# First full version of a fused two-layer kernel: GroupNorm plus 3×3 local attention, then GroupNorm plus modulated deformable convolution, in raw Bass with hand-built semaphore queues

A Trainium2 kernel in raw Bass, reviewed for correctness before it was run.

## The reference

~~~python
import numpy as np
import jax
import jax.numpy as jnp
def _softmax(x, axis=-1):
    return jax.nn.softmax(x, axis=axis)
def _gelu(x):
    return jax.nn.gelu(x, approximate=True)
def _silu(x):
    return jax.nn.silu(x)
def _sigmoid(x):
    return jax.nn.sigmoid(x)
def _layernorm(x, axis=-1, eps=1e-5):
    m = jnp.mean(x, axis=axis, keepdims=True)
    v = jnp.var(x, axis=axis, keepdims=True)
    return (x - m) / jnp.sqrt(v + eps)
def _scatter_add(tgt, idx, src, axis=0):
    return tgt.at[idx].add(src)
def _segment_sum(src, seg, n):
    return jax.ops.segment_sum(src, seg, n)
kernel_name = 'mk_conv_preact_d2_conv_nchw256_38b39b'
def setup_inputs(seed: int = 0):
    np.random.seed(seed)
    _w = jnp.asarray
    def _rec_inputs():
        import jax
        import jax.numpy as jnp
        _gk = jax.random.key(seed)
        x = 7.22e-05 + 1 * jax.random.normal(jax.random.fold_in(_gk, 1), (8, 256, 64, 64), jnp.float32)
        return x
    x = _rec_inputs()
    def _L0_conv_setup():
        import jax, jax.numpy as jnp
        import numpy as np
        H_HEADS = 4
        KSIZE = 3
        K2 = KSIZE * KSIZE
        PAD = KSIZE // 2
        def _extract_patches(t, k, pad):
            B, C, H, W = t.shape
            tp = jnp.pad(t, ((0, 0), (0, 0), (pad, pad), (pad, pad)))
            pats = [tp[:, :, i:i + H, j:j + W] for i in range(k) for j in range(k)]
            return jnp.stack(pats, axis=2)
        key = jax.random.key(seed)
        ks = jax.random.split(key, 6)
        C = 256
        x = jax.random.normal(ks[0], (8, C, 64, 64), dtype=jnp.float32)
        w_qkv = jax.random.normal(ks[1], (3 * C, C), dtype=jnp.float32) * 0.02
        w_kg = jax.random.normal(ks[2], (H_HEADS * K2, 3 * C // H_HEADS), dtype=jnp.float32) * 0.02
        b_kg = jnp.zeros((H_HEADS * K2,), dtype=jnp.float32)
        alpha = jnp.float32(0.5)
        beta = jnp.float32(0.5)
        w_proj = jax.random.normal(ks[3], (C, C), dtype=jnp.float32) * 0.02
        return {'x': x, 'w_qkv': w_qkv, 'w_kg': w_kg, 'b_kg': b_kg, 'alpha': alpha, 'beta': beta, 'w_proj': w_proj}
    _L0_conv_all = _L0_conv_setup()
    _L0_conv_in = {k: v for k, v in _L0_conv_all.items() if k in ('w_qkv', 'w_kg', 'b_kg', 'alpha', 'beta', 'w_proj', )}
    del _L0_conv_all
    def _L1_conv_setup():
        import jax, jax.numpy as jnp
        import numpy as np
        K = 3
        PAD = 1
        STRIDE = 1
        def _modulated_dcn(x, w_off, b_off, w):
            B, C, H, W = x.shape
            KK = K * K
            om = jax.lax.conv_general_dilated(x, w_off, (STRIDE, STRIDE), [(PAD, PAD), (PAD, PAD)], dimension_numbers=('NCHW', 'OIHW', 'NCHW')) + b_off[None, :, None, None]
            Ho, Wo = (om.shape[2], om.shape[3])
            off = om[:, :2 * KK].reshape(B, KK, 2, Ho, Wo)
            mask = jax.nn.sigmoid(om[:, 2 * KK:3 * KK])
            ky, kx = jnp.meshgrid(jnp.arange(K), jnp.arange(K), indexing='ij')
            base_y = (jnp.arange(Ho) * STRIDE - PAD)[:, None]
            base_x = (jnp.arange(Wo) * STRIDE - PAD)[None, :]
            py = base_y[None, None] + ky.reshape(KK)[None, :, None, None] + off[:, :, 0]
            px = base_x[None, None] + kx.reshape(KK)[None, :, None, None] + off[:, :, 1]
            y0f = jnp.floor(py)
            x0f = jnp.floor(px)
            ly = py - y0f
            lx = px - x0f
            y0 = y0f.astype(jnp.int32)
            x0 = x0f.astype(jnp.int32)
            xf = x.reshape(B, C, H * W)
            def samp(yi, xi):
                valid = ((yi >= 0) & (yi < H) & (xi >= 0) & (xi < W)).astype(x.dtype)
                idx = jnp.clip(yi, 0, H - 1) * W + jnp.clip(xi, 0, W - 1)
                v = jnp.take_along_axis(xf, idx.reshape(B, 1, -1), axis=2)
                return v.reshape(B, C, KK, Ho, Wo) * valid[:, None]
            v = samp(y0, x0) * ((1 - ly) * (1 - lx))[:, None] + samp(y0, x0 + 1) * ((1 - ly) * lx)[:, None] + samp(y0 + 1, x0) * (ly * (1 - lx))[:, None] + samp(y0 + 1, x0 + 1) * (ly * lx)[:, None]
            v = v * mask[:, None]
            return jnp.einsum('bckhw,ock->bohw', v, w.reshape(w.shape[0], C, KK))
        key = jax.random.key(seed)
        k0, k1, k2 = jax.random.split(key, 3)
        B, C, H, W = (4, 256, 64, 64)
        Cout = 256
        x = jax.random.normal(k0, (B, C, H, W), jnp.float32)
        w_off = jax.random.normal(k1, (27, C, K, K), jnp.float32) * 0.01
        b_off = jnp.zeros((27,), jnp.float32)
        w = jax.random.normal(k2, (Cout, C, K, K), jnp.float32) * 0.05
        return {'x': x, 'w_off': w_off, 'b_off': b_off, 'w': w}
    _L1_conv_all = _L1_conv_setup()
    _L1_conv_in = {k: v for k, v in _L1_conv_all.items() if k in ('w_off', 'b_off', 'w', )}
    del _L1_conv_all
    return {
        "x": x,
        "L0_conv_w_qkv": _L0_conv_in["w_qkv"],
        "L0_conv_w_kg": _L0_conv_in["w_kg"],
        "L0_conv_b_kg": _L0_conv_in["b_kg"],
        "L0_conv_alpha": _L0_conv_in["alpha"],
        "L0_conv_beta": _L0_conv_in["beta"],
        "L0_conv_w_proj": _L0_conv_in["w_proj"],
        "L1_conv_w_off": _L1_conv_in["w_off"],
        "L1_conv_b_off": _L1_conv_in["b_off"],
        "L1_conv_w": _L1_conv_in["w"],
    }
def reference(x, L0_conv_w_qkv, L0_conv_w_kg, L0_conv_b_kg, L0_conv_alpha, L0_conv_beta, L0_conv_w_proj, L1_conv_w_off, L1_conv_b_off, L1_conv_w):
    import jax
    import jax.numpy as jnp
    def _L0_conv_ref(x, w_qkv, w_kg, b_kg, alpha, beta, w_proj):
        import jax, jax.numpy as jnp
        import numpy as np
        H_HEADS = 4
        KSIZE = 3
        K2 = KSIZE * KSIZE
        PAD = KSIZE // 2
        def _extract_patches(t, k, pad):
            B, C, H, W = t.shape
            tp = jnp.pad(t, ((0, 0), (0, 0), (pad, pad), (pad, pad)))
            pats = [tp[:, :, i:i + H, j:j + W] for i in range(k) for j in range(k)]
            return jnp.stack(pats, axis=2)
        B, C, H, W = x.shape
        h, d, k2 = (H_HEADS, C // H_HEADS, K2)
        L = H * W
        qkv = jnp.einsum('oc,bchw->bohw', w_qkv, x)
        q, k_, v = jnp.split(qkv, 3, axis=1)
        q_flat = q.reshape(B, h, d, L)
        k_patch = _extract_patches(k_, KSIZE, PAD).reshape(B, h, d, k2, L)
        v_patch = _extract_patches(v, KSIZE, PAD).reshape(B, h, d, k2, L)
        logits = jnp.einsum('bhdl,bhdkl->bhkl', q_flat, k_patch)
        attn = jax.nn.softmax(logits, axis=2)
        attn_out = jnp.einsum('bhkl,bhdkl->bhdl', attn, v_patch).reshape(B, C, H, W)
        cat = qkv.reshape(B, h, 3 * C // h, L)
        w_kg_g = w_kg.reshape(h, k2, 3 * C // h)
        kernel = jnp.einsum('hkc,bhcl->bhkl', w_kg_g, cat) + b_kg.reshape(1, h, k2, 1)
        conv_out = jnp.einsum('bhkl,bhdkl->bhdl', kernel, v_patch).reshape(B, C, H, W)
        out = alpha * conv_out + beta * attn_out
        out = jnp.einsum('oc,bchw->bohw', w_proj, out)
        return out
    def _L1_conv_ref(x, w_off, b_off, w):
        import jax, jax.numpy as jnp
        import numpy as np
        K = 3
        PAD = 1
        STRIDE = 1
        def _modulated_dcn(x, w_off, b_off, w):
            B, C, H, W = x.shape
            KK = K * K
            om = jax.lax.conv_general_dilated(x, w_off, (STRIDE, STRIDE), [(PAD, PAD), (PAD, PAD)], dimension_numbers=('NCHW', 'OIHW', 'NCHW')) + b_off[None, :, None, None]
            Ho, Wo = (om.shape[2], om.shape[3])
            off = om[:, :2 * KK].reshape(B, KK, 2, Ho, Wo)
            mask = jax.nn.sigmoid(om[:, 2 * KK:3 * KK])
            ky, kx = jnp.meshgrid(jnp.arange(K), jnp.arange(K), indexing='ij')
            base_y = (jnp.arange(Ho) * STRIDE - PAD)[:, None]
            base_x = (jnp.arange(Wo) * STRIDE - PAD)[None, :]
            py = base_y[None, None] + ky.reshape(KK)[None, :, None, None] + off[:, :, 0]
            px = base_x[None, None] + kx.reshape(KK)[None, :, None, None] + off[:, :, 1]
            y0f = jnp.floor(py)
            x0f = jnp.floor(px)
            ly = py - y0f
            lx = px - x0f
            y0 = y0f.astype(jnp.int32)
            x0 = x0f.astype(jnp.int32)
            xf = x.reshape(B, C, H * W)
            def samp(yi, xi):
                valid = ((yi >= 0) & (yi < H) & (xi >= 0) & (xi < W)).astype(x.dtype)
                idx = jnp.clip(yi, 0, H - 1) * W + jnp.clip(xi, 0, W - 1)
                v = jnp.take_along_axis(xf, idx.reshape(B, 1, -1), axis=2)
                return v.reshape(B, C, KK, Ho, Wo) * valid[:, None]
            v = samp(y0, x0) * ((1 - ly) * (1 - lx))[:, None] + samp(y0, x0 + 1) * ((1 - ly) * lx)[:, None] + samp(y0 + 1, x0) * (ly * (1 - lx))[:, None] + samp(y0 + 1, x0 + 1) * (ly * lx)[:, None]
            v = v * mask[:, None]
            return jnp.einsum('bckhw,ock->bohw', v, w.reshape(w.shape[0], C, KK))
        return _modulated_dcn(x, w_off, b_off, w)
    def _gn(v, G=32, eps=1e-5):
        B_, C_, H_, W_ = v.shape
        g = v.reshape(B_, G, C_ // G, H_, W_)
        m = jnp.mean(g, axis=(2, 3, 4), keepdims=True)
        s = jnp.var(g, axis=(2, 3, 4), keepdims=True)
        return ((g - m) / jnp.sqrt(s + eps)).reshape(v.shape)
    def _ln_c(v, eps=1e-6):
        m = jnp.mean(v, axis=1, keepdims=True)
        s = jnp.var(v, axis=1, keepdims=True)
        return (v - m) / jnp.sqrt(s + eps)
    def _ln_t(v, eps=1e-5):
        m = jnp.mean(v, axis=-1, keepdims=True)
        s = jnp.var(v, axis=-1, keepdims=True)
        return (v - m) / jnp.sqrt(s + eps)
    def _to_tokens(v):
        B_, C_, H_, W_ = v.shape
        return v.reshape(B_, C_, H_ * W_).transpose(0, 2, 1)
    def _from_tokens(t, like):
        B_, C_, H_, W_ = like.shape
        return t.transpose(0, 2, 1).reshape(B_, C_, H_, W_)
    x = x + _L0_conv_ref(_gn(x), L0_conv_w_qkv, L0_conv_w_kg, L0_conv_b_kg, L0_conv_alpha, L0_conv_beta, L0_conv_w_proj)
    x = x + _L1_conv_ref(_gn(x), L1_conv_w_off, L1_conv_b_off, L1_conv_w)
    return x
_drawn_inputs = setup_inputs
def setup_inputs(seed=0):
    import zlib
    import numpy as np
    out = dict(_drawn_inputs(seed))
    spreads = {'L0_conv_b_kg': (0.0, 0.361), 'L1_conv_b_off': (0.0, 0.1)}
    factors = {'L0_conv_w_kg': 3.348}
    for name, (base, spread) in spreads.items():
        noise = np.random.default_rng([zlib.crc32(name.encode()), seed]).standard_normal(out[name].shape)
        drawn = base * np.exp(spread * noise) if base else spread * noise
        out[name] = jnp.asarray(drawn.astype(out[name].dtype))
    for name, factor in factors.items():
        out[name] = (out[name] * factor).astype(out[name].dtype)
    return out
~~~

## The kernel

A first version; none has passed the check yet.

The kernel computes both residual layers for all eight images in fp32 on one core. Each engine gets an in-order program from `Queue`, which records explicit waits, and ring objects hand out PSUM banks. Layer one works in eight-row chunks with halo rows in three KV slots. Layer two writes normalised pixels to a DRAM table whose rows hold pixel (y, x) and (y+1, x), so one gather of 1024 floats brings all four bilinear corners. The front half of image b+1 is interleaved with the gather and contraction of image b.

~~~python
from contextlib import ExitStack
import concourse.bass as bass
from concourse import mybir
F32 = mybir.dt.float32
U32 = mybir.dt.uint32
I32 = mybir.dt.int32
ALU = mybir.AluOpType
ACT = mybir.ActivationFunctionType
AX = mybir.AxisListType
P = 128
C = 256
H = W = 64
L = H * W
CH = 512
NCH = L // CH
RO = 8
EW = W + 2
EH = H + 1
NE = EW * EH
NX = 12
NG = 6
NV = 4
class Queue:
    def __init__(self, sem):
        self.sem, self.n, self.prog = sem, 0, []
    def do(self, fn, *waits, sig=True):
        if sig:
            self.n += 1
        self.prog.append((waits, fn, (self.sem, 1) if sig else None))
        return (self.sem, self.n) if sig else None
    def dma(self, fn, slot, *waits):
        slot.n += 16
        self.prog.append((waits, fn, (slot.sem, 16)))
        return (slot.sem, slot.n)
    def run(self, eng):
        seen = {}
        for waits, fn, signal in self.prog:
            need = {}
            for w in waits:
                if w is not None:
                    need[w[0].name] = max(need.get(w[0].name, (0, None))[0], w[1]), w[0]
            for name, (value, sem) in need.items():
                if seen.get(name, 0) < value:
                    seen[name] = value
                    eng.wait_ge(sem, value)
            ins = fn(eng)
            if signal is not None:
                ins.then_inc(signal[0], signal[1])
class Slot:
    def __init__(self, sem):
        self.sem, self.n = sem, 0
class Ring:
    def __init__(self, items):
        self.items, self.i = items, 0
        self.free = [()] * len(items)
    def take(self):
        k = self.i % len(self.items)
        self.i += 1
        return k, self.items[k], self.free[k]
def build(nc, x, wqkv, wkg, bkg, alpha, beta, wproj, woff, boff, wconv,
          ident, g8, z64, bsel, selo, base, out):
    NB = x.shape[0]
    ctx = ExitStack()
    with ctx:
        def sb(name, shape, dt=F32):
            return ctx.enter_context(nc.sbuf_tensor(name, shape, dt))
        def sem(name):
            return ctx.enter_context(nc.semaphore(name))
        s_wqkv = sb("s_wqkv", [P, 2, 768])
        s_wkg = sb("s_wkg", [P, 6, 96])
        s_wproj = sb("s_wproj", [P, 2, C])
        s_woff = sb("s_woff", [P, 2, 9, 32])
        s_wconv = sb("s_wconv", [P, 2, 9, C])
        s_ident = sb("s_ident", [P, P])
        s_g8 = sb("s_g8", [P, P])
        s_z64 = sb("s_z64", [P, 64])
        s_bsel = sb("s_bsel", [96, 6, P])
        s_selo = sb("s_selo", [96, 27])
        s_base = sb("s_base", [P, 4, 18])
        s_ab = sb("s_ab", [P, 36])
        s_al = sb("s_al", [P, 2])
        s_bo = sb("s_bo", [P, 27])
        row = sb("row", [1, 72])
        X = [sb(f"X{i}", [P, 2, CH]) for i in range(NX)]
        XN = [sb(f"XN{i}", [P, 2, CH]) for i in range(2)]
        KV = [sb(f"KV{i}", [P, 2, 2, RO + 2, EW]) for i in range(3)]
        QB = [sb(f"QB{i}", [P, 2, CH]) for i in range(2)]
        PD = sb("PD", [P, 2, RO + 2, EW])
        Cpos = sb("Cpos", [P, 4, 96])
        G = [sb(f"G{i}", [P, 1024]) for i in range(NG)]
        V = [sb(f"V{i}", [P, C]) for i in range(NV)]
        VT = [sb(f"VT{i}", [P, CH]) for i in range(4)]
        IDX = [sb(f"IDX{i}", [P, 32 * 9], U32) for i in range(2)]
        WT = [sb(f"WT{i}", [P, 32 * 9, 4]) for i in range(2)]
        st1 = sb("st1", [P, 2, 8, 6])
        st2 = sb("st2", [P, 2, 8, 6])
        mv = sb("mv", [P, 2, 2])
        gnt = sb("gnt", [P, 4, 2])
        gn1 = [sb(f"gn1_{i}", [P, 2, 2]) for i in range(2)]
        gn2 = [sb(f"gn2_{i}", [P, 2, 2]) for i in range(2)]
        E = [sb(f"E{i}", [P, CH]) for i in range(3)]
        PR = [sb(f"PR{i}", [P, CH]) for i in range(2)]
        ACX = sb("ACX", [P, 6 * C])
        AC = ACX[:, 0:2 * CH].rearrange("p (h n) -> p h n", h=2)
        LS = sb("LS", [96, CH])
        KS = sb("KS", [96, CH])
        CT = LS
        sm = sb("sm", [P, 3, 16])
        SC = sb("SC", [P, 432])
        sd, se, sk = SC[:, 0:144], SC[:, 144:288], SC[:, 288:432]
        TT = ACX[0:88, :].rearrange("p (a c) -> p a c", c=C)
        OM = LS
        pp, pf, pg = [SC[:, i:i + 72].rearrange("p (t k) -> p t k", t=4) for i in (0, 72, 144)]
        pi = SC[:, 216:288].bitcast(I32).rearrange("p (t k) -> p t k", t=4)
        pm, pq, pix, pm0 = [SC[:, i:i + 36].rearrange("p (t k) -> p t k", t=4) for i in (288, 324, 360, 396)]
        ps = [ctx.enter_context(nc.psum_tensor(f"ps{i}", [P, CH], F32)) for i in range(8)]
        CV = ps[0:2]
        VTP = Ring(ps[2:4])
        BCP = Ring(ps[4:6])
        MMP = Ring(ps[6:8])
        T = [nc.dram_tensor(f"table{i}", [NE, 512], F32, kind="Internal").ap() for i in range(2)]
        pe = Queue(sem("pe"))
        dve = Queue(sem("dve"))
        act = Queue(sem("act"))
        pool = Queue(sem("pool"))
        sp = Queue(sem("sp"))
        d_w = [Slot(sem(f"d_w{i}")) for i in range(15)]
        d_zero = [Slot(sem(f"d_zero{i}")) for i in range(4)]
        d_x = [Slot(sem(f"d_x{i}")) for i in range(NX)]
        d_xs = [Slot(sem(f"d_xs{i}")) for i in range(2)]
        d_g = [Slot(sem(f"d_g{i}")) for i in range(NG)]
        d_t = [Slot(sem(f"d_t{i}")) for i in range(2)]
        d_o = [Slot(sem(f"d_o{i}")) for i in range(NX)]
        def load(k, dst, src):
            return sp.dma(lambda e: e.dma_start(dst, src), d_w[k])
        w_qkv = load(0, s_wqkv[:, :, :], wqkv.rearrange("(h p) o -> p h o", p=P))
        w_kg = load(1, s_wkg[:, :, :], wkg.rearrange("m p o -> p m o"))
        w_proj = load(2, s_wproj[:, :, :], wproj.rearrange("(h p) o -> p h o", p=P))
        w_off = load(3, s_woff[:, :, :, :], woff.rearrange("(h p) t o -> p h t o", p=P))
        w_conv = load(4, s_wconv[:, :, :, :], wconv.rearrange("(h p) t o -> p h t o", p=P))
        w_id = load(5, s_ident[:, :], ident)
        w_g8 = load(6, s_g8[:, :], g8)
        w_z64 = load(7, s_z64[:, :], z64)
        w_bsel = load(8, s_bsel[:, :, :], bsel)
        w_selo = load(9, s_selo[:, :], selo)
        w_base = load(10, s_base[:, :, :], base)
        w_r0 = load(11, row[0:1, 0:36], bkg)
        w_r1 = load(12, row[0:1, 36:63], boff)
        w_r2 = load(13, row[0:1, 63:64], alpha)
        w_r3 = load(14, row[0:1, 64:65], beta)
        b_ab = pool.do(lambda e: e.partition_broadcast(s_ab[:, :], row[0:1, 0:36]), w_r0)
        b_bo = pool.do(lambda e: e.partition_broadcast(s_bo[:, :], row[0:1, 36:63]), w_r1)
        b_al = pool.do(lambda e: e.partition_broadcast(s_al[:, :], row[0:1, 63:65]), w_r2, w_r3)
        m_pd = dve.do(lambda e: e.memset(PD[:, :, :, :], 0.0))
        m_kv = [dve.do(lambda e, i=i: e.memset(KV[i][:, :, :, :, :], 0.0)) for i in range(3)]
        m_cp = dve.do(lambda e: e.memset(Cpos[:, :, :], 0.0))
        m_z = dve.do(lambda e: e.memset(G[0][:, 0:512], 0.0))
        c_ab = dve.do(lambda e: e.tensor_scalar(s_ab[:, :], s_ab[:, :], s_al[:, 0:1], None, ALU.mult), b_ab, b_al)
        c_base = dve.do(lambda e: e.tensor_tensor(
            s_base[:, :, :], s_base[:, :, :], s_bo[:, 0:18].unsqueeze(1).broadcast_to([P, 4, 18]), ALU.add), w_base, b_bo)
        zeroed = []
        for i in range(2):
            for n, (dst, src) in enumerate([(T[i][0:EW, 0:C], G[0][0:EW, 0:C]),
                                            (T[i][(EH - 1) * EW:EH * EW, C:2 * C], G[0][0:EW, 0:C])]):
                zeroed.append(sp.dma(lambda e, dst=dst, src=src: e.dma_start(dst, src), d_zero[2 * i + n], m_z))
        x_in = {}
        x_free = [()] * NX
        gn1_ready, gn2_ready = {}, {}
        x1_done = {}
        table_ready, idx_ready = {}, {}
        gather_done = {}
        q_free = [(), ()]
        kv_free = [(), (), ()]
        kv_row = {}
        xn_free = [(), ()]
        pd_free = [()]
        g_free = [()] * NG
        vt_free = [()] * 4
        cv_free = [()]
        v_free = [()] * NV
        unit_of = {"g": 0}
        at = {"n": 0, "stored": 0}
        phase_free = {"a": (), "o": ()}
        lerp_done = {}
        def xv(b, c):
            k = (b * NCH + c) % NX
            return k, X[k]
        def load_x(b, c):
            k, t = xv(b, c)
            x_in[b, c] = sp.dma(lambda e: e.dma_start(
                t[:, :, :], x[b, :, :].rearrange("(h p) n -> p h n", p=P)[:, :, c * CH:(c + 1) * CH]),
                d_x[k], *x_free[k])
        def norm_finish(stats, last, dst, dst_free):
            m = [dve.do(lambda e, h=h: e.bn_aggr(mv[:, h, :], stats[:, h, :, :].rearrange("p a b -> p (a b)")), *last)
                 for h in range(2)]
            k, bank, free = MMP.take()
            p1 = pe.do(lambda e: e.matmul(bank[:, 0:2], s_g8[:, :], mv[:, :, 0], start=True, stop=True), *m, *free, w_g8)
            a = dve.do(lambda e: e.tensor_copy(dst[:, 0, :], bank[:, 0:2]), p1, *dst_free)
            b = dve.do(lambda e: e.tensor_tensor(gnt[:, 0, :], mv[:, :, 0], dst[:, 0, :], ALU.subtract), a)
            b = dve.do(lambda e: e.tensor_tensor(gnt[:, 1, :], gnt[:, 0, :], gnt[:, 0, :], ALU.mult), b)
            b = dve.do(lambda e: e.tensor_tensor(gnt[:, 2, :], gnt[:, 1, :], mv[:, :, 1], ALU.add), b)
            p2 = pe.do(lambda e: e.matmul(bank[:, 2:4], s_g8[:, :], gnt[:, 2, :], start=True, stop=True), b)
            b = dve.do(lambda e: e.tensor_scalar(gnt[:, 3, :], bank[:, 2:4], 1e-5, None, ALU.add), p2)
            MMP.free[k] = (b,)
            s = act.do(lambda e: e.activation(gnt[:, 1, :], gnt[:, 3, :], ACT.Sqrt), b)
            return dve.do(lambda e: e.reciprocal(dst[:, 1, :], gnt[:, 1, :]), s)
        def stats1(b):
            last = []
            for c in range(NCH):
                k = c % 2
                r = sp.dma(lambda e, k=k, c=c: e.dma_start(
                    XN[k][:, :, :], x[b, :, :].rearrange("(h p) n -> p h n", p=P)[:, :, c * CH:(c + 1) * CH]),
                    d_xs[k], *xn_free[k])
                last = [dve.do(lambda e, k=k, c=c, h=h: e.bn_stats(st1[:, h, c, :], XN[k][:, h, :]), r) for h in range(2)]
                xn_free[k] = tuple(last)
                yield
            gn1_ready[b] = norm_finish(st1, last, gn1[b % 2], ())
            yield
        def qkv(b, c):
            gi = b * NCH + c
            k, xt = xv(b, c)
            g = gn1[b % 2]
            n = c % 2
            nr = [dve.do(lambda e, h=h: e.tensor_scalar(
                XN[n][:, h, :], xt[:, h, :], g[:, 0, h:h + 1], g[:, 1, h:h + 1], ALU.subtract, ALU.mult),
                x_in[b, c], gn1_ready[b], *xn_free[n]) for h in range(2)]
            yield
            slot = KV[gi % 3]
            qs = QB[gi % 2]
            ev = []
            done = None
            if c == 0:
                kv_row[b, 0, "top"] = [dve.do(lambda e: e.memset(
                    slot[:, :, :, 0, :].rearrange("p a h w -> p (a h) w"), 0.0), *kv_free[gi % 3], m_kv[gi % 3])]
            if c == NCH - 1:
                kv_row[b, c, "bottom"] = [dve.do(lambda e: e.memset(
                    slot[:, :, :, RO + 1, :].rearrange("p a h w -> p (a h) w"), 0.0), *kv_free[gi % 3], m_kv[gi % 3])]
            up, down = [], []
            for m in range(6):
                j, bank, free = MMP.take()
                for h in range(2):
                    done = pe.do(lambda e, m=m, h=h, bank=bank: e.matmul(
                        bank[:, :], s_wqkv[:, h, m * P:(m + 1) * P], XN[n][:, h, :], start=(h == 0), stop=(h == 1)),
                        *nr, *free, w_qkv, sig=(h == 1))
                if m < 2:
                    a = act.do(lambda e, m=m, bank=bank: e.activation(qs[:, m, :], bank[:, :], ACT.Copy), done, *q_free[gi % 2])
                    ev.append(a)
                    MMP.free[j] = (a,)
                else:
                    kv, h = m // 2 - 1, m % 2
                    view = bank[:, :].rearrange("p (r w) -> p r w", w=W)
                    a = act.do(lambda e, kv=kv, h=h, view=view: e.activation(
                        slot[:, kv, h, 1:RO + 1, 1:W + 1], view, ACT.Copy), done, *kv_free[gi % 3], m_kv[gi % 3])
                    ev.append(a)
                    last = [a]
                    if c > 0:
                        a = act.do(lambda e, kv=kv, h=h, view=view: e.activation(
                            KV[(gi - 1) % 3][:, kv, h, RO + 1, 1:W + 1], view[:, 0, :], ACT.Copy),
                            done, *kv_free[(gi - 1) % 3])
                        up.append(a)
                        last.append(a)
                    if c < NCH - 1:
                        a = act.do(lambda e, kv=kv, h=h, view=view: e.activation(
                            KV[(gi + 1) % 3][:, kv, h, 0, 1:W + 1], view[:, RO - 1, :], ACT.Copy),
                            done, *kv_free[(gi + 1) % 3], m_kv[(gi + 1) % 3])
                        down.append(a)
                        last.append(a)
                    MMP.free[j] = tuple(last)
                yield
            xn_free[n] = (done,)
            kv_row[b, c, "own"] = ev
            if c > 0:
                kv_row[b, c - 1, "bottom"] = up
            if c < NCH - 1:
                kv_row[b, c + 1, "top"] = down
        def attend(b, c):
            gi = b * NCH + c
            slot = KV[gi % 3]
            qs = QB[gi % 2]
            own, top, bottom = kv_row[b, c, "own"], kv_row[b, c, "top"], kv_row[b, c, "bottom"]
            halo = [*top, *bottom]
            ready = [*own, *halo]
            vq = qs[:, :, :].rearrange("p h (r w) -> p h r w", w=W)
            er = Ring(E)
            er.free = list(phase_free["e"])
            jl, lbank, lfree = MMP.take()
            units = [(3 * g + j, g, j, h) for j in range(3) for h in range(2) for g in range(3)]
            e_last, l_last = None, None
            for n, (t, g, j, h) in enumerate(units):
                i, et, free = er.take()
                e_last = dve.do(lambda e, et=et, g=g, j=j, h=h: e.tensor_tensor(
                    et[:, :].rearrange("p (r w) -> p r w", w=W), vq[:, h, :, :],
                    slot[:, 0, h, g:g + RO, j:j + W], ALU.mult), *ready, *free, *phase_free["o"])
                off = 32 - (4 * j + 2 * h)
                l_last = pe.do(lambda e, et=et, g=g, off=off, j=j, h=h: e.matmul(
                    lbank[32 * g:32 * g + 32, :], s_z64[:, off:off + 32], et[:, :],
                    start=(j == 0 and h == 0), stop=(j == 2 and h == 1)), e_last, *lfree, w_z64)
                er.free[i] = (l_last,)
                if n % 6 == 5:
                    yield
            phase_free["e"] = er.free
            jk, kbank, kfree = MMP.take()
            cats = [qs[:, 0, :], qs[:, 1, :]] + [slot[:, kv, h, 1:RO + 1, 1:W + 1] for kv in range(2) for h in range(2)]
            for m in range(6):
                o = kbank[0:96, :] if m < 2 else kbank[0:96, :].rearrange("p (r w) -> p r w", w=W)
                k_last = pe.do(lambda e, m=m, o=o: e.matmul(o, s_wkg[:, m, :], cats[m], start=(m == 0), stop=(m == 5)),
                               *ready, *kfree, w_kg, sig=(m == 5))
            q_free[gi % 2] = (e_last, k_last)
            ls = act.do(lambda e: e.activation(LS[:, :], lbank[0:96, :], ACT.Copy), l_last, *phase_free["ls"], *phase_free["o"])
            MMP.free[jl] = (ls,)
            ks = act.do(lambda e: e.activation(KS[:, :], kbank[0:96, :], ACT.Copy), k_last, *phase_free["ks"])
            MMP.free[jk] = (ks,)
            yield
            jt, lt, free = MMP.take()
            for i in range(4):
                tl = pe.do(lambda e, i=i: e.transpose(lt[:, 96 * i:96 * i + 96], LS[:, P * i:P * i + P], s_ident[0:96, 0:96]),
                           ls, *free, w_id, sig=(i == 3))
            ju, kt, free = MMP.take()
            for i in range(4):
                tk = pe.do(lambda e, i=i: e.transpose(kt[:, 96 * i:96 * i + 96], KS[:, P * i:P * i + P], s_ident[0:96, 0:96]),
                           ks, *free, sig=(i == 3))
            phase_free["ks"] = (tk,)
            yield
            lv = lt[:, 0:384].rearrange("p (a c) -> p a c", c=32)[:, :, 0:12]
            kv_ = kt[:, 0:384].rearrange("p (a c) -> p a c", c=32)[:, :, 0:12]
            lr = lt[:, 0:384].rearrange("p (t g c) -> p t g c", t=4, g=3)[:, :, :, 0:12].rearrange(
                "p t g (j h) -> p t h g j", j=3)
            def full(ap16):
                return ap16.rearrange("p (t h) -> p t h", t=4)
            mx = dve.do(lambda e: e.tensor_reduce(full(sm[:, 0, :]), lr, AX.XY, ALU.max), tl)
            subs = []
            for t in range(4):
                subs.append(dve.do(lambda e, t=t: e.tensor_tensor(
                    sd[:, 36 * t:36 * t + 36].rearrange("p (g j h) -> p g j h", g=3, j=3),
                    lt[:, 96 * t:96 * t + 96].rearrange("p (g c) -> p g c", c=32)[:, :, 0:12].rearrange("p g (j h) -> p g j h", j=3),
                    sm[:, 0, 4 * t:4 * t + 4].unsqueeze(1).unsqueeze(1).broadcast_to([P, 3, 3, 4]), ALU.subtract), mx))
            kk = dve.do(lambda e: e.tensor_scalar(
                sk[:, :].rearrange("p (a c) -> p a c", c=12), kv_, s_al[:, 0:1], None, ALU.mult), tk, b_al)
            MMP.free[jt] = (subs[-1],)
            MMP.free[ju] = (kk,)
            ex = act.do(lambda e: e.activation(se[:, :], sd[:, :], ACT.Exp), subs[-1])
            kk = dve.do(lambda e: e.tensor_tensor(
                sk[:, :].rearrange("p (t c) -> p t c", t=4), sk[:, :].rearrange("p (t c) -> p t c", t=4),
                s_ab[:, :].unsqueeze(1).broadcast_to([P, 4, 36]), ALU.add), kk, c_ab)
            yield
            su = dve.do(lambda e: e.tensor_reduce(
                full(sm[:, 1, :]), se[:, :].rearrange("p (t a h) -> p t h a", t=4, h=4), AX.X, ALU.add), ex)
            su = dve.do(lambda e: e.reciprocal(sm[:, 2, :], sm[:, 1, :]), su)
            su = dve.do(lambda e: e.tensor_scalar(sm[:, 1, :], sm[:, 2, :], s_al[:, 1:2], None, ALU.mult), su)
            en = dve.do(lambda e: e.tensor_tensor(
                sd[:, :].rearrange("p (t a h) -> p t a h", t=4, h=4), se[:, :].rearrange("p (t a h) -> p t a h", t=4, h=4),
                full(sm[:, 1, :]).unsqueeze(2).broadcast_to([P, 4, 9, 4]), ALU.mult), su)
            cp = dve.do(lambda e: e.tensor_tensor(
                Cpos[:, :, :].rearrange("p t (g c) -> p (t g) c", c=32)[:, :, 0:12],
                sd[:, :].rearrange("p (a c) -> p a c", c=12), sk[:, :].rearrange("p (a c) -> p a c", c=12), ALU.add),
                en, kk, m_cp, *phase_free["cp"])
            yield
            jc, cb, free = MMP.take()
            for i in range(4):
                tc = pe.do(lambda e, i=i: e.transpose(cb[0:96, P * i:P * i + P], Cpos[:, i, :], s_ident[:, :]), cp, *free, sig=(i == 3))
            phase_free["cp"] = (tc,)
            ct = act.do(lambda e: e.activation(CT[:, :], cb[0:96, :], ACT.Copy), tc)
            MMP.free[jc] = (ct,)
            yield
            acc = [None, None]
            pr = Ring(PR)
            pr.free = list(phase_free["pr"])
            for n, (t, g, j, h) in enumerate(units):
                i, bank, free = BCP.take()
                bc = pe.do(lambda e, g=g, j=j, h=h, bank=bank: e.matmul(
                    bank[:, :], s_bsel[32 * g:32 * g + 32, 2 * j + h, :], CT[32 * g:32 * g + 32, :], start=True, stop=True),
                    ct, *free, w_bsel)
                first = acc[h] is None
                o = AC[:, h, :]
                if not first:
                    k, o, pfree = pr.take()
                    o = o[:, :]
                else:
                    pfree = phase_free["ac"]
                pd = dve.do(lambda e, bank=bank, g=g, j=j, h=h, o=o: e.tensor_tensor(
                    o.rearrange("p (r w) -> p r w", w=W), bank[:, :].rearrange("p (r w) -> p r w", w=W),
                    slot[:, 1, h, g:g + RO, j:j + W], ALU.mult), bc, *pfree, *phase_free["o"])
                BCP.free[i] = (pd,)
                if first:
                    acc[h] = pd
                else:
                    acc[h] = pool.do(lambda e, h=h, o=o: e.tensor_tensor(AC[:, h, :], AC[:, h, :], o, ALU.add), pd, acc[h])
                    pr.free[k] = (acc[h],)
                if n % 3 == 2:
                    yield
            phase_free["pr"] = pr.free
            phase_free["ls"] = (bc,)
            kv_free[gi % 3] = (pd, k_last)
            k, xt = xv(b, c)
            last = []
            for oh in range(2):
                i, bank, free = MMP.take()
                for h in range(2):
                    pj = pe.do(lambda e, oh=oh, h=h, bank=bank: e.matmul(
                        bank[:, :], s_wproj[:, h, oh * P:(oh + 1) * P], AC[:, h, :], start=(h == 0), stop=(h == 1)),
                        *acc, *free, w_proj, sig=(h == 1))
                a = dve.do(lambda e, oh=oh, bank=bank: e.tensor_tensor(xt[:, oh, :], bank[:, :], xt[:, oh, :], ALU.add), pj, x_in[b, c])
                MMP.free[i] = (a,)
                last.append((oh, a))
            phase_free["ac"] = (pj,)
            last = [dve.do(lambda e, oh=oh: e.bn_stats(st2[:, oh, c, :], xt[:, oh, :]), a) for oh, a in last]
            x1_done[b, c] = last
            phase_free["a"] = tuple(last) + (tc, bc, pj)
            yield
        def layer0(b):
            for c in range(2):
                load_x(b, c)
            yield from stats1(b)
            yield from qkv(b, 0)
            for c in range(NCH):
                if c + 2 < NCH:
                    while b * NCH + c + 2 - NX >= at["stored"]:
                        yield "later"
                    load_x(b, c + 2)
                if c + 1 < NCH:
                    yield from qkv(b, c + 1)
                yield from attend(b, c)
            gn2_ready[b] = norm_finish(st2, x1_done[b, NCH - 1], gn2[b % 2], ())
            yield
        def offsets(b, c):
            g = gn2[b % 2]
            par = b % 2
            fill = []
            def norm(h, rows, src):
                fill.append(dve.do(lambda e: e.tensor_scalar(
                    PD[:, h, rows, 1:W + 1], src, g[:, 0, h:h + 1], g[:, 1, h:h + 1], ALU.subtract, ALU.mult),
                    gn2_ready[b], m_pd, *pd_free[0]))
            for h in range(2):
                v = [xv(b, cc)[1][:, h, :].rearrange("p (r w) -> p r w", w=W) if 0 <= cc < NCH else None
                     for cc in (c - 1, c, c + 1)]
                norm(h, slice(1, RO + 1), v[1])
                if c > 0:
                    norm(h, slice(0, 1), v[0][:, RO - 1:RO, :])
                if c < NCH - 1:
                    norm(h, slice(RO + 1, RO + 2), v[2][:, 0:1, :])
            for r, edge in ((0, c == 0), (RO + 1, c == NCH - 1)):
                if edge:
                    fill.append(dve.do(lambda e, r=r: e.memset(PD[:, :, r, :], 0.0), m_pd, *pd_free[0]))
            yield
            tt = []
            flat = PD[:, :, :, :].rearrange("p h r w -> p h (r w)")
            for i in range(3):
                k, bank, free = BCP.take()
                for s in range(2):
                    for h in range(2):
                        at = EW + 88 * (2 * i + s)
                        q = pe.do(lambda e, s=s, h=h, at=at, bank=bank: e.transpose(
                            bank[0:88, (2 * s + h) * P:(2 * s + h + 1) * P], flat[:, h, at:at + 88], s_ident[:, :]),
                            *fill, *free, w_id, sig=(s == 1 and h == 1))
                tt.append(act.do(lambda e, i=i, bank=bank: e.activation(
                    TT[:, 2 * i:2 * i + 2, :].rearrange("p a c -> p (a c)"), bank[0:88, :], ACT.Copy), q, *phase_free["tt"]))
                BCP.free[k] = (tt[-1],)
            stored = []
            for half in range(2):
                at = (RO * c + 1 - half) * EW
                dst = T[par][at:at + RO * EW, half * C:(half + 1) * C].rearrange("(a p) c -> p a c", p=88)
                stored.append(sp.dma(lambda e, dst=dst: e.dma_start(dst, TT[:, :, :]), d_t[half],
                                     *tt, *gather_done.get(b - 2, ())))
            phase_free["tt"] = tuple(stored)
            phase_free["ac"] = tuple(stored)
            table_ready[b] = tuple(stored)
            yield
            j, ob, free = BCP.take()
            for jj in range(3):
                for h in range(2):
                    for g3 in range(3):
                        om = pe.do(lambda e, jj=jj, h=h, g3=g3: e.matmul(
                            ob[32 * g3:32 * g3 + 32, :].rearrange("p (r w) -> p r w", w=W), s_woff[:, h, 3 * g3 + jj, :],
                            PD[:, h, g3:g3 + RO, jj:jj + W], start=(jj == 0 and h == 0), stop=(jj == 2 and h == 1)),
                            *fill, *free, w_off, sig=(jj == 2 and h == 1 and g3 == 2))
            pd_free[0] = (om, q)
            oe = act.do(lambda e: e.activation(OM[:, :], ob[0:96, :], ACT.Copy), om, *phase_free["om"])
            BCP.free[j] = (oe,)
            yield
            j, tb, free = BCP.take()
            for i in range(4):
                ot = pe.do(lambda e, i=i: e.matmul(tb[:, 27 * i:27 * i + 27], OM[:, P * i:P * i + P], s_selo[:, :],
                                                   start=True, stop=True), oe, *free, w_selo, sig=(i == 3))
            phase_free["om"] = (ot,)
            tv3 = tb[:, 0:108].rearrange("p (t k) -> p t k", t=4)
            for k in range(2):
                a = dve.do(lambda e, k=k: e.scalar_tensor_tensor(
                    pp[:, :, k:18:2], s_base[:, :, k:18:2], float(RO * c * (1 - k)), tv3[:, :, k:18:2], ALU.add, ALU.add), ot, c_base)
            z = dve.do(lambda e: e.tensor_tensor(
                pm[:, :, :], tv3[:, :, 18:27], s_bo[:, 18:27].unsqueeze(1).broadcast_to([P, 4, 9]), ALU.add), ot, b_bo)
            BCP.free[j] = (z,)
            z = act.do(lambda e: e.activation(pq[:, :, :], pm[:, :, :], ACT.Exp, scale=-1.0), z)
            a = dve.do(lambda e: e.tensor_scalar(pp[:, :, :], pp[:, :, :], -1.0, 64.0, ALU.max, ALU.min), a)
            yield
            f = dve.do(lambda e: e.tensor_copy(pi[:, :, :], pp[:, :, :]), a)
            z = dve.do(lambda e: e.tensor_scalar(pq[:, :, :], pq[:, :, :], 1.0, None, ALU.add), z)
            f = dve.do(lambda e: e.tensor_copy(pf[:, :, :], pi[:, :, :]), f)
            z = dve.do(lambda e: e.reciprocal(pm[:, :, :], pq[:, :, :]), z)
            f = dve.do(lambda e: e.tensor_tensor(pg[:, :, :], pf[:, :, :], pp[:, :, :], ALU.is_gt), f)
            f = dve.do(lambda e: e.tensor_tensor(pf[:, :, :], pf[:, :, :], pg[:, :, :], ALU.subtract), f)
            f = dve.do(lambda e: e.tensor_scalar(pf[:, :, :], pf[:, :, :], 63.0, None, ALU.min), f)
            fy = pf[:, :, :].rearrange("p t (k s) -> p t k s", s=2)
            lv = pg[:, :, :].rearrange("p t (k s) -> p t k s", s=2)
            i1 = dve.do(lambda e: e.scalar_tensor_tensor(
                pix[:, :, :], fy[:, :, :, 0], float(EW), fy[:, :, :, 1], ALU.mult, ALU.add), f)
            l1 = dve.do(lambda e: e.tensor_tensor(pg[:, :, :], pp[:, :, :], pf[:, :, :], ALU.subtract), f)
            idv = IDX[par][:, 36 * c:36 * c + 36].rearrange("p (t k) -> p t k", t=4)
            wv = [WT[par][:, 36 * c:36 * c + 36, q].rearrange("p (t k) -> p t k", t=4) for q in range(4)]
            old = lerp_done.get((b - 2, c), ())
            i1 = dve.do(lambda e: e.tensor_scalar(idv, pix[:, :, :], float(EW + 1), None, ALU.add), i1, *old)
            m1 = dve.do(lambda e: e.tensor_tensor(pq[:, :, :], pm[:, :, :], lv[:, :, :, 0], ALU.mult), l1, z)
            m0 = dve.do(lambda e: e.tensor_tensor(pm0[:, :, :], pm[:, :, :], pq[:, :, :], ALU.subtract), m1)
            w3 = dve.do(lambda e: e.tensor_tensor(wv[3], pq[:, :, :], lv[:, :, :, 1], ALU.mult), m1, *old)
            w2 = dve.do(lambda e: e.tensor_tensor(wv[2], pm0[:, :, :], lv[:, :, :, 1], ALU.mult), m0, *old)
            w1 = dve.do(lambda e: e.tensor_tensor(wv[1], pq[:, :, :], wv[3], ALU.subtract), w3, *old)
            w0 = dve.do(lambda e: e.tensor_tensor(wv[0], pm0[:, :, :], wv[2], ALU.subtract), w2, *old)
            idx_ready[b, c] = (i1, w0, w1)
            phase_free["o"] = (w0, w1, i1, ot)
            yield
        def offset_phase(b):
            for c in range(NCH):
                yield from offsets(b, c)
        def deform(b):
            units = [(c, t) for c in range(NCH) for t in range(9)]
            flat = [(c, t, i) for c, t in units for i in range(4)]
            got = {}
            par = b % 2
            at["n"] = 0
            def issue(upto):
                while at["n"] < min(upto, len(flat)):
                    c, t, i = flat[at["n"]]
                    s = unit_of["g"] % NG
                    unit_of["g"] += 1
                    col = (4 * c + i) * 9 + t
                    got[c, t, i] = (s, pool.dma(lambda e, s=s, col=col: e.indirect_dma_start(
                        G[s][:, :], None, T[par], bass.IndirectOffsetOnAxis(ap=IDX[par][:, col:col + 1], axis=0)),
                        d_g[s], *g_free[s], *table_ready[b], *idx_ready[b, c], *zeroed))
                    at["n"] += 1
            def contract(c, t, vts):
                for oh in range(2):
                    for h in range(2):
                        k, ev = vts[h]
                        cv = pe.do(lambda e, oh=oh, h=h, k=k: e.matmul(
                            CV[oh][:, :], s_wconv[:, h, t, oh * P:(oh + 1) * P], VT[k][:, :],
                            start=(t == 0 and h == 0), stop=(t == 8 and h == 1)),
                            ev, *cv_free[0], w_conv, sig=(oh == 1))
                        if oh == 1:
                            vt_free[k] = (cv,)
                if t == 8:
                    kx, xt = xv(b, c)
                    adds = [dve.do(lambda e, oh=oh: e.tensor_tensor(xt[:, oh, :], CV[oh][:, :], xt[:, oh, :], ALU.add), cv)
                            for oh in range(2)]
                    cv_free[0] = tuple(adds)
                    st = sp.dma(lambda e: e.dma_start(
                        out[b, :, :].rearrange("(h p) n -> p h n", p=P)[:, :, c * CH:(c + 1) * CH], xt[:, :, :]), d_o[kx], *adds)
                    x_free[kx] = (st,)
                    at["stored"] += 1
            pend = None
            nv = 0
            issue(NG)
            for n, (c, t) in enumerate(units):
                wt = WT[par]
                banks = [VTP.take() for h in range(2)]
                tr = None
                for pair in range(2):
                    vs = []
                    for i in (2 * pair, 2 * pair + 1):
                        s, ev = got[c, t, i]
                        col = (4 * c + i) * 9 + t
                        k = nv % NV
                        nv += 1
                        a = act.do(lambda e, s=s, k=k, col=col: e.activation(
                            V[k][:, :], G[s][:, 0:C], ACT.Copy, scale=wt[:, col, 0:1]), ev, *idx_ready[b, c], *v_free[k])
                        vs.append([i, s, k, col, a])
                    for q in range(1, 4):
                        for u in vs:
                            i, s, k, col, a = u
                            u[4] = dve.do(lambda e, s=s, k=k, col=col, q=q: e.scalar_tensor_tensor(
                                V[k][:, :], G[s][:, q * C:(q + 1) * C], wt[:, col, q:q + 1], V[k][:, :], ALU.mult, ALU.add), a)
                    for i, s, k, col, a in vs:
                        g_free[s] = (a,)
                        for h in range(2):
                            tr = pe.do(lambda e, i=i, h=h, k=k, bank=banks[h][1]: e.transpose(
                                bank[:, P * i:P * i + P], V[k][:, h * P:(h + 1) * P], s_ident[:, :]),
                                a, *banks[h][2], w_id)
                        v_free[k] = (tr,)
                    issue(4 * n + 2 * pair + 2 + NG)
                lerp_done[b, c] = (a,)
                vts = []
                for h in range(2):
                    k = (2 * n + h) % 4
                    ev = act.do(lambda e, k=k, bank=banks[h][1]: e.activation(VT[k][:, :], bank[:, :], ACT.Copy), tr, *vt_free[k])
                    VTP.free[banks[h][0]] = (ev,)
                    vts.append((k, ev))
                if pend is not None:
                    contract(*pend)
                pend = (c, t, vts)
                yield
            contract(*pend)
            gather_done[b] = tuple(got[NCH - 1, 8, i][1] for i in range(4)) + (lerp_done[b, NCH - 1][0],)
            yield
        for key, val in (("e", [()] * 3), ("ls", ()), ("ks", ()), ("cp", ()), ("pr", [()] * 2), ("ac", ()),
                         ("tt", ()), ("om", ())):
            phase_free[key] = val
        def front(b):
            yield from layer0(b)
            yield from offset_phase(b)
        steps = sum(1 for _ in front(0))
        for b in range(NB):
            fr = front(b + 1) if b + 1 < NB else iter(())
            done = 0
            for n, _ in enumerate(deform(b)):
                while done < (n + 1) * steps // (NCH * 9):
                    if next(fr, "later") == "later":
                        break
                    done += 1
            for _ in fr:
                pass
        for d in d_o:
            if d.n:
                sp.prog.append(((((d.sem), d.n),), lambda e: e.nop(), None))
        block = ctx.enter_context(nc.Block())
        @block.tensor
        def _(eng):
            pe.run(eng)
        @block.vector
        def _(eng):
            dve.run(eng)
        @block.scalar
        def _(eng):
            act.run(eng)
        @block.gpsimd
        def _(eng):
            pool.run(eng)
        @block.sync
        def _(eng):
            sp.run(eng)
def layouts(np, inputs):
    f = {k: np.asarray(v) for k, v in inputs.items()}
    nb = f["x"].shape[0]
    a = {"x": np.ascontiguousarray(f["x"]).reshape(nb, C, L)}
    a["wqkv"] = np.ascontiguousarray(f["L0_conv_w_qkv"].T)
    kg = f["L0_conv_w_kg"].reshape(4, 9, 192)
    wkg = np.zeros((6, P, 96), kg.dtype)
    for o in range(768):
        h, cc = divmod(o, 192)
        for t in range(9):
            wkg[o // P, o % P, 32 * (t // 3) + 4 * (t % 3) + h] = kg[h, t, cc]
    a["wkg"] = wkg
    a["bkg"] = np.ascontiguousarray(f["L0_conv_b_kg"].reshape(4, 9).T).reshape(1, 36)
    a["alpha"] = f["L0_conv_alpha"].reshape(1, 1)
    a["beta"] = f["L0_conv_beta"].reshape(1, 1)
    a["wproj"] = np.ascontiguousarray(f["L0_conv_w_proj"].T)
    woff = np.zeros((C, 9, 32), f["L1_conv_w_off"].dtype)
    woff[:, :, 0:27] = f["L1_conv_w_off"].reshape(27, C, 9).transpose(1, 2, 0)
    a["woff"] = woff
    a["boff"] = f["L1_conv_b_off"].reshape(1, 27)
    a["wconv"] = np.ascontiguousarray(f["L1_conv_w"].reshape(C, C, 9).transpose(1, 2, 0))
    p = np.arange(P)
    a["ident"] = np.eye(P, dtype=np.float32)
    a["g8"] = np.kron(np.eye(16), np.full((8, 8), 0.125)).astype(np.float32)
    z = np.zeros((P, 64), np.float32)
    z[p, 32 + p // 64] = 1.0
    a["z64"] = z
    bs = np.zeros((96, 6, P), np.float32)
    for g in range(3):
        for j in range(3):
            for h in range(2):
                bs[32 * g + 4 * j + 2 * h + p // 64, 2 * j + h, p] = 1.0
    a["bsel"] = bs
    so = np.zeros((96, 27), np.float32)
    for g in range(3):
        so[32 * g + np.arange(27), np.arange(27)] = 1.0
    a["selo"] = so
    t, k = np.arange(4), np.arange(9)
    base = np.zeros((P, 4, 9, 2), np.float32)
    base[..., 0] = 2 * t[None, :, None] + (p // 64)[:, None, None] + (k // 3)[None, None, :] - 1
    base[..., 1] = (p % 64)[:, None, None] + (k % 3)[None, None, :] - 1
    a["base"] = base.reshape(P, 4, 18)
    return a
def kernel(**inputs):
    import numpy as np
    import concourse.bacc as bacc
    from concourse.bass_utils import run_bass_kernel_spmd
    arrays = layouts(np, inputs)
    nb = arrays["x"].shape[0]
    nc = bacc.Bacc("TRN2", target_bir_lowering=False, num_devices=1)
    args = {n: nc.dram_tensor(f"in_{n}", a.shape, mybir.dt.from_np(a.dtype), kind="ExternalInput").ap()
            for n, a in arrays.items()}
    out = nc.dram_tensor("out", (nb, C, L), F32, kind="ExternalOutput").ap()
    build(nc, out=out, **args)
    r = run_bass_kernel_spmd(nc, [{f"in_{n}": a for n, a in arrays.items()}], core_ids=[0])
    return r.results[0]["out"].reshape(nb, C, H, W)
~~~

## The check

The check is the build for the chip, then a run in the instruction-level simulator with its race detector on. The run must end, and the outputs must be finite and agree with the reference within bounds. The ways it can end:

A. it passes
B. a data race: two accesses to the same memory (SBUF, PSUM or DRAM) that nothing orders, a PSUM bank conflict among them
C. a semaphore race: a wait that different increments can meet, or an increment or clear that is not ordered with a wait and can change what the wait sees
D. deadlock or hang: instructions wait on each other for ever, whether the build finds the cycle, the simulator stops, or the run times out
E. NaN or inf turns up in an output or on the way
F. wrong values: finite, but they differ from the reference by more than the check allows
G. a read of memory that was never written or still holds another tile's data, or an access out of bounds
H. the build refuses the kernel: no space, an operand or instruction that the hardware rules do not allow, or a check of the builder such as low-precision accumulation
I. the chip stops the program with an error

## The review, before the run

**Deadlock and semaphore counts.** Every wait tuple comes from an earlier `do` or `dma`, and each queue runs in emission order, so the wait graph has no cycle. The host loop `while b * NCH + c + 2 - NX >= at["stored"]` ends. After `deform(b)`, stored is 8b+8, and the largest left side is 8b+3. Engine counters reach roughly 9,000 (PE) and 12,500 (DVE). No DMA semaphore has two transfers in flight:
- `d_t` stores wait on `tt`, which waited on the previous stores.
- `d_xs` loads wait on the consumer of the previous load.
- `d_g` gathers wait on `g_free`.
- `d_x` and `d_o` alternate through `x_free`.

**Late-bound lambdas.** Everything is replayed after building, so each lambda was checked for loop variables. `bank`, `et`, `view`, `o`, `dst`, `col`, `s` and `k` are bound as defaults. `lt`, `kt`, `cb`, `ob` and `tb` are each assigned once per generator call. `at` inside `offsets` is a local bound by default. Safe.

**PSUM.** There are eight tensors of one bank each. `MMP` and `BCP` are touched only by the front generator, while `VTP` and `CV` are touched only by `deform`, so a yield cannot take a bank whose `free` is stale. In `attend` the seven `MMP` takes alternate, and each `free` is recorded before its bank comes round. The three interleaved groups in `lbank` and `ob` occupy different 32-partition quadrants. Their start flags therefore do not clear each other under the Trainium skill's PSUM page.

**KV slots.** `qkv(gi)` writes slots gi, gi−1 and gi+1. The last belonged to chunk gi−2, already attended and recorded in `kv_free`. The edge memsets and ACT evictions on one slot are unordered, but they touch different rows.

**Aliases.**
- `CT = LS = OM`: `ct` waits `tc`, later on PE than the reads of LS. `oe` waits `om`, later than the last `bc`.
- `TT` over `AC`: ACT waits `q`, later than `pj`. The next AC write waits `phase_free["ac"] = tuple(stored)`.
- `SC`: the ACT Exp in each phase is waited on by DVE before reuse.

**Image-parity buffers.** `T`, `IDX` and `WT` are reused two images later, behind `gather_done` and `lerp_done`. The last lerp implies all earlier gathers finished. `zeroed` protects `G[0]`. The zero fills and `stored` writes to T are byte-disjoint.

**Indices.** Coordinates clamp to [−1, 64] and the floor is at most 63. The index is 66·fy + fx + 67, from 0 to 4288. The final gather covers table rows 4288 and 4289 of 4290, exactly in bounds. First-half row 0 and second-half row 64 are zeroed, and every other entry is stored. Clamping to 64 gives fraction 1 on a zero neighbour, as the reference requires. The convert-then-`is_gt` floor is correct under either rounding mode.

**Layouts.** Tap order 3g+j, head 2h+p//64, the `z64` slice offset (22 to 32), `bsel`, `wkg`, alpha times bias, the (y, x) offset channels and `wconv` all match the reference. Group variance is the mean of the channel variance plus the squared mean deviation, with eps 1e-5.

**Uninitialised reads.** KV borders, PD borders and unused Cpos columns are memset. PSUM reads stop at 384, 108, 88 or 96 as written.

**Space.** SBUF sums to 212,224 bytes per partition against about 208 KiB. That is tight: padding the odd small tensors to 32 bytes adds about 160 bytes. It fits with several hundred bytes left.

**Operand rules.** `subs` is split per t to keep three free dimensions. The `mx` reduce uses four. Matmul operands start at partitions 0, 32 or 64. No VectorE instruction has two PSUM tensor inputs, and GpSimd never touches PSUM.

**Least trusted.** `e.indirect_dma_start(G[s][:, :], None, T[par], ...)` has 1024-wide output rows against 512-wide table rows. It needs the index stride to come from the table and the run length from the output. A builder check on row shapes would refuse it. `partition_broadcast` without further arguments and the four-dimensional reduce are smaller build risks.

No missing order and no wrong value was found.

Chances: A 63%, B 8%, C 2%, D 4%, E 2%, F 5%, G 4%, H 11%, I 1%.

Forecast: A.

## The result

The version passed the check.

## Why

The run shows only that the whole program passes. No earlier try and no run with a part left out is shown, so the reasons below come from the code.

**Order of emission against recorded frees.** A wait can only name an event that has already been emitted. In `layer0`, `yield from qkv(b, c + 1)` comes before `yield from attend(b, c)`. When chunk gi is projected, chunk gi−2 has been attended and, within an image, chunk gi−1 has not. The halo write into slot gi+1 reuses the slot of gi−2, and its wait is `*kv_free[(gi + 1) % 3], m_kv[(gi + 1) % 3]`. That record exists, because `kv_free[gi % 3] = (pd, k_last)` was set by `attend` of gi−2. With `qkv` one chunk further ahead, the recorded free would have been stale and the write would have raced with a live reader.

**Two generators, disjoint banks.** `deform(b)` and `front(b + 1)` are interleaved on the host, and a bank could be taken by one while the other still owed its free. The split `CV = ps[0:2]`, `VTP = Ring(ps[2:4])`, `BCP = Ring(ps[4:6])`, `MMP = Ring(ps[6:8])` prevents it: only `deform` uses the first two and only the front uses the others. `CV` stays open over nine taps, so one shared bank could have put another `start=True` inside that accumulation.

**Three groups in one bank.** The logits go to `lbank[32 * g:32 * g + 32, :]`, one 32-partition quadrant per g. The Trainium skill's PSUM page says that a starting matmul clears written-bits per bank and quadrant. Each group therefore keeps its own sum. Groups packed within one quadrant would have shared written-bits, so that a later start could have cleared those of a group still open.

**Gather slots.** `issue(4 * n + 2 * pair + 2 + NG)` runs after `g_free[s] = (a,)` for the pair. Item m reuses the slot of item m−6, and at that point all items below 4n+2·pair+2 have recorded frees. Issuing earlier would have attached an old free to a buffer still being read.

**The table and its corners.** Index 66·fy + fx + 67 is row (fy+1), column (fx+1) of a 65 × 66 grid. One 1024-float gather reads table rows idx and idx+1, which are corners (y,x), (y+1,x), (y,x+1), (y+1,x+1). The weights `wv[0]` to `wv[3]` follow that order. The `min` with 63.0 keeps the largest index at 4288, so the read ends exactly at row 4290. Without it, a coordinate clamped to 64 would give an index up to 4355 and read out of bounds.

**Shared scratch.** `TT` lies over `AC`, and `phase_free["ac"] = tuple(stored)` makes the next attention wait for the table stores. `OM` and `CT` are `LS`, and `ls` waits on both `phase_free["ls"]` and `phase_free["o"]`, the latter holding `ot`. At `ls` the wait on `l_last`, which PE runs after both `bc` and `ot`, already covers those two, so the extra names there record the order without adding to it.

**X ring.** The host loop `while b * NCH + c + 2 - NX >= at["stored"]` keeps the `load_x(b, c + 2)` calls from taking `x_free[k]` before the store that sets it is emitted. The first two loads of an image have no such guard; any earlier user of their slots is in image b−2, whose stores have all been emitted by then.

**Space.** The buffers sum to 212,224 bytes per partition, against about 212,992 usable.

The pass shows that the builder accepts a 1024-wide gather from a 512-wide table. It does not show how close the values came to the bounds, nor which waits are redundant.

## On a chip

The pass leaves open whether the chip runs the indirect gather with destination rows twice the table row in the same way; nothing shown covers that form on silicon. The ScalarE skill page measures Exp up to 165 ULP and Sqrt up to 58 ULP off on inputs in [1,2), so softmax, mask and norm values may differ slightly; no run on a chip is shown.

## The review in hindsight

The forecast was right. What decided it was setting the emission order against the recorded frees, for instance "The last belonged to chunk gi−2, already attended and recorded in `kv_free`", together with the observation that the two interleaved generators share no PSUM ring. In hand-synchronised code built by generators, a stale free record is a likely race, and the review checked the PSUM banks and the KV slots for it; it did not write out the same check for `E`, `PR`, `V`, `VT`, `XN` and `QB`.

The gather bound, "from 0 to 4288", and the SBUF sum of 212,224 were worked out with numbers and hold on a recount.

The place it trusted least, the wide gather, was left open as a build risk. Nothing shown before the run settles it, so carrying weight on H was fair.

One small gap: it did not count hardware semaphores. There are 5 queue semaphores and 53 DMA slots, 58 in all, under the 256 on the core, of which some are reserved. The claim that each `MMP` free is recorded before its bank comes round was stated without listing the seven takes, although listing them confirms it.

## What to carry to other kernels

When a host-side generator emits several engine programs, check at every buffer take that the free event it reads was recorded by the last user, by walking the emission order rather than the run order. Give interleaved generators disjoint PSUM banks, and give accumulation groups that are open together in one bank separate 32-partition quadrants. For a gather that reads past its index row, work out the largest index plus the run length against the table size.
